# A change to a kernel

A Trainium2 kernel in raw Bass. Each change is traced through the code before it is run; then its result is given, and at the end why.

## The inputs

The reference program's inputs, by name, type and shape:

~~~text
L0_attn_x: float32 [8, 1024, 256]
L0_attn_W_attn: float32 [768, 256]
L0_attn_b_attn: float32 [768]
L0_attn_W_proj: float32 [256, 256]
L0_attn_b_proj: float32 [256]
L0_attn_rel_emb: float32 [32, 16]
L0_ffn_in_proj_w: float32 [768, 256]
L0_ffn_in_proj_b: float32 [768]
L0_ffn_out_proj_w: float32 [256, 256]
L0_ffn_out_proj_b: float32 [256]
L0_ffn_ln1_g: float32 [256]
L0_ffn_ln1_b: float32 [256]
L0_ffn_ln2_g: float32 [256]
L0_ffn_ln2_b: float32 [256]
L0_ffn_wg: float32 [256, 8]
L0_ffn_w1: float32 [8, 256, 1024]
L0_ffn_b1: float32 [8, 1024]
L0_ffn_w2: float32 [8, 1024, 256]
L0_ffn_b2: float32 [8, 256]
~~~

## The kernel

This version passes the check below. Parts that the changes do not touch are left out, as marked.

~~~python
from contextlib import ExitStack
import numpy as np
import concourse.bass as bass
from concourse import mybir
F32 = mybir.dt.float32
BF16 = mybir.dt.bfloat16
I32 = mybir.dt.int32
U32 = mybir.dt.uint32
ALU = mybir.AluOpType
ACT = mybir.ActivationFunctionType
AX = mybir.AxisListType
P = 128
B, T, C = 8, 1024, 256
S = B * T
KB = C // P
TILES = S // P
GT = 4
GW = GT * P
# ... lines 19 to 22 left out
NE = 8
FF = 1024
CAP = S // NE
AH = 16
AD = C // AH
HG = 4
# ... lines 29 to 39 left out
class Core:
    def __init__(self, nc, ctx):
        self.nc, self.ctx = nc, ctx
        self.ps = ctx.enter_context(nc.psum_tensor("banks", [P, 8, 512], F32))
        self.indirect = [ctx.enter_context(nc.semaphore(f"indirect{i}")) for i in range(16)]
    def keep(self, name, shape, dt=F32):
        return self.ctx.enter_context(self.nc.sbuf_tensor(name, shape, dt))
class Phase(ExitStack):
    def __init__(self, core, name):
        super().__init__()
        self.core, self.name, self.sems = core, name, []
    def sb(self, name, shape, dt=F32):
        return self.enter_context(self.core.nc.sbuf_tensor(f"{self.name}_{name}", shape, dt))
    def sem(self, name):
        sem = self.enter_context(self.core.nc.semaphore(f"{self.name}_{name}"))
        self.sems.append(sem)
        return sem
# ... lines 57 to 59 left out
    def _clear(self):
        for sem in self.sems:
            self.core.nc.gpsimd.sem_clear(sem)
        self.core.nc.all_engine_barrier()
def wait_apart(eng, sem, value):
    eng.wait_ge(sem, value)
    if not isinstance(value, int):
        eng.nop(nofuse=True)
def row_bcast(ap_1d, n):
    return bass.AP(tensor=ap_1d.tensor, offset=ap_1d.offset, ap=[[0, P], [1, n]])
# ... lines 70 to 74 left out
            body(it * 2 + u, u)
    for g in range(count - hi, count):
        body(g, g % 2)
def under(g, k):
# ... lines 79 to 85 stand in the diff
    core.identb = core.keep("identb", [P, P], BF16)
    core.mask = core.keep("mask", [P, 4 * P], BF16)
    core.before = core.keep("before", [P, P])
    core.ones = core.keep("ones", [P, P])
    core.winT = core.keep("winT", [P, KB, 3 * C])
    core.woutT = core.keep("woutT", [P, KB, C])
    core.wattnT = core.keep("wattnT", [P, KB, 3 * C])
    core.wprojT = core.keep("wprojT", [P, KB, C])
    core.wg = core.keep("wg", [P, KB, NE])
    core.rows = {k: core.keep("row_" + k, [P, C]) for k in
                 ("ffn_v", "ffn_out", "ln1_g", "ln1_b", "ln2_g", "ln2_b", "attn_v", "proj")}
    core.ffn_qk_b = core.keep("ffn_qk_b", [P, 4])
    core.attn_qk_b = core.keep("attn_qk_b", [P, 4])
# ... lines 99 to 104 stand in the diff
    with Phase(core, "const") as ph:
# ... lines 106 to 120 stand in the diff
        line = ph.sb("line", [AH, 2, 3 * P])
        zero = ph.sb("zero", [AH, P])
# ... lines 123 to 130 stand in the diff
        for m in range(6):
            jobs.append((m, core.winT, m * P))
        for m in range(2):
            jobs.append((6 + m, core.woutT, m * P))
        for m in range(6):
            jobs.append((8 + m, core.wattnT, m * P))
        for m in range(2):
            jobs.append((14 + m, core.wprojT, m * P))
        block = ph.block()
        @block.sync
        def _(sp):
            for k, (name, at, n) in enumerate((("L0_ffn_in_proj_w", 0, 6), ("L0_ffn_out_proj_w", 6, 2),
                                               ("L0_attn_W_attn", 8, 6), ("L0_attn_W_proj", 14, 2))):
                sp.dma_start(wraw[:, at:at + n, :], d[name].rearrange("(m p) c -> p m c", p=P)).then_inc(s_w, 16)
            with nc.allow_non_contiguous_dma("small transposed loads"):
                sp.dma_start(embT[:, :], d["L0_attn_rel_emb"].rearrange("b h -> h b")).then_inc(s_emb, 16)
                sp.dma_start(core.ffn_qk_b[:, :], d["L0_ffn_in_proj_b"][0:2 * C].rearrange("(j p) -> p j", p=P)).then_inc(s_emb, 16)
                sp.dma_start(core.attn_qk_b[:, :], d["L0_attn_b_attn"][0:2 * C].rearrange("(j p) -> p j", p=P)).then_inc(s_emb, 16)
            sp.dma_start(b1raw[:, :], d["L0_ffn_b1"].rearrange("e (k p) -> (e k) p", p=P)).then_inc(s_b1, 16)
            sp.wait_ge(s_linesb, 2)
            sp.dma_start(relrow, line[:, :, :]).then_inc(s_line, 16)
            sp.wait_ge(s_line, 16)
            for way in range(2):
# ... lines 154 to 171 stand in the diff
            nc.gpsimd.memset(core.ones[:, :], 1.0).then_inc(s_pool, 1)
            pool.wait_ge(s_pool, 2)
            nc.gpsimd.affine_select(out=core.ident[:, :], in_=core.ident[:, :], compare_op=ALU.not_equal, fill=1.0,
                                    base=0, pattern=[[-1, P]], channel_multiplier=1).then_inc(s_ident, 1)
            nc.gpsimd.affine_select(out=core.before[:, :], in_=core.ones[:, :], compare_op=ALU.is_gt, fill=0.0,
                                    base=0, pattern=[[1, P]], channel_multiplier=-1).then_inc(s_pool, 1)
            nc.gpsimd.iota(col[:, :], pattern=[[1, P]], base=P, channel_multiplier=-1).then_inc(s_ident, 1)
            nc.gpsimd.memset(flip[:, :], 0.0).then_inc(s_pool, 1)
            pool.wait_ge(s_pool, 4)
            nc.gpsimd.affine_select(out=flip[:, :], in_=flip[:, :], compare_op=ALU.not_equal, fill=1.0,
                                    base=1 - P, pattern=[[1, P]], channel_multiplier=1).then_inc(s_flip, 1)
            nc.gpsimd.memset(core.mhalf[:, :], -0.5).then_inc(s_pool, 1)
        @block.vector
        def _(dve):
# ... lines 186 to 191 left out
            dve.wait_ge(s_emb, 48)
            link(nc.vector.tensor_scalar(rel[:, :], embT[:, :], -1.0, embT[:, NBUCKET - 1:NBUCKET], ALU.mult, ALU.add))
            for j, (b, lo) in enumerate(order):
                hi = order[j + 1][1] if j + 1 < len(order) else 2 * P
                w, at = hi - lo, 2 * P - hi
                while w:
                    step = min(w, P)
                    nc.vector.tensor_scalar(line[:, 0, at:at + step], zero[:, 0:step], rel[:, b:b + 1], None, ALU.add)
                    at, w = at + step, w - step
                w, at = hi - lo + (hi == 2 * P), P - 1 + lo
                while w:
                    step = min(w, P)
                    nc.vector.tensor_scalar(line[:, 1, at:at + step], zero[:, 0:step], rel[:, b:b + 1], None, ALU.add)
                    at, w = at + step, w - step
            nc.vector.memset(line[:, 1, 0:P - 1], BIG).then_inc(s_linesb, 1)
            nc.vector.memset(line[:, 0, 2 * P:3 * P], BIG).then_inc(s_linesb, 1)
# ... lines 208 to 210 left out
            link(nc.vector.tensor_copy(colf[:, :], coli[:, :]))
            for h in range(FH):
                link(nc.vector.tensor_scalar(core.mask[:, h * P:(h + 1) * P], colf[:, :], 1.0, -BIG, ALU.min, ALU.mult))
            dve.wait_ge(s_rows, 16 * 9)
# ... lines 215 to 235 stand in the diff
            for dst, src, n in (("ffn_v", d["L0_ffn_in_proj_b"][2 * C:3 * C], C), ("ffn_out", d["L0_ffn_out_proj_b"], C),
                                ("ln1_g", d["L0_ffn_ln1_g"], C), ("ln1_b", d["L0_ffn_ln1_b"], C),
# ... lines 238 to 255 stand in the diff
            pe.wait_ge(s_w, 64)
            for i, (slot, _, _) in enumerate(jobs):
                if i >= 4:
                    pe.wait_ge(s_tsb, i - 3)
                for k in range(KB):
                    mm = nc.tensor.transpose(core.ps[:, i % 4, k * P:(k + 1) * P], wraw[:, slot, k * P:(k + 1) * P],
                                             core.ident[:, :])
# ... lines 263 to 281 stand in the diff
    rowsg = rows.rearrange("(p t) c -> p t c", p=P)
    with Phase(core, name) as ph:
        xin = ph.sb("xin", [P, 2, GT, C])
# ... lines 285 to 304 left out
        s_load = [ph.sem("load0"), ph.sem("load1")]
        s_store = [ph.sem("store0"), ph.sem("store1")]
        s_ahead = [ph.sem("ahead0"), ph.sem("ahead1")]
        s_xb = ph.sem("xb")
        (s_xst, s_xmv, s_xve, s_xrs, s_xn, s_xres, s_xTps, s_xTsb, s_qkps, s_qsb, s_ksb, s_vps, s_vsb,
         s_sps, s_negm, s_exp, s_rinv, s_pn, s_pTps, s_pTsb, s_ops, s_osb, s_yps, s_res, s_yst, s_ymv, s_yve, s_yrs,
         s_yn, s_ymul, s_y1, s_gx, s_lgps, s_lgT, s_lgtr, s_lgsb, s_kz, s_seed) = (ph.sem(x) for x in (
# ... lines 312 to 314 left out
        s_back, s_wback, s_cols, s_gh, s_sums, s_zeros, s_centred, s_gps, s_gate = (ph.sem(x) for x in (
            "back", "wback", "cols", "gh", "sums", "zeros", "centred", "gps", "gate"))
        bank = [core.ps[:, i, :] for i in range(8)]
# ... lines 318 to 323 left out
        def _(sp):
# ... lines 325 to 348 left out
        def _(pe):
# ... lines 350 to 549 left out
        def _(act):
# ... lines 551 to 639 left out
        def _(dve):
# ... lines 641 to 694 left out
            def q_out(n, u, j):
# ... lines 696 to 698 left out
                nc.vector.tensor_scalar(qT[:, u, j, :], bank[QK], core.ffn_qk_b[:, j:j + 1], FD ** -0.5,
                                        ALU.add, ALU.mult).then_inc(s_qsb, 1)
            def v_out(n, u, h):
# ... lines 702 to 704 left out
                nc.vector.tensor_tensor(vv[:, u, 2 * h:2 * h + 2, :], bank[VY].rearrange("p (t c) -> p t c", t=2),
                                        over(core.rows["ffn_v"][:, :], 2, 1), ALU.add).then_inc(s_vsb, 1)
# ... lines 707 to 711 left out
            def logits_out(n):
                dve.wait_ge(s_lgtr, n + 1)
                dve.wait_ge(s_yrs, n + 1)
                for t in range(GT):
                    at = GW // 2 + (t % 2 * 2 + t // 2) * NE
# ... lines 717 to 721 left out
            def gate_weights():
# ... lines 723 to 731 left out
                for i in range(2):
                    for k in range(KB):
                        nc.vector.tensor_scalar(gh[:, k, i * NE:(i + 1) * NE], core.wg[:, k, :], cols[:, 2 * i + k:2 * i + k + 1],
                                                None, ALU.mult).then_inc(s_gh, 1)
# ... lines 736 to 797 left out
        def _(pool):
# ... lines 799 to 806 left out
            def y_scale(n, u):
                pool.wait_ge(s_yn, n + 1)
                nc.gpsimd.tensor_tensor(y1[:, u, :, :], y1[:, u, :, :], over(core.rows["ln1_g"][:, :], GT, 1),
                                        ALU.mult).then_inc(s_ymul, 1)
# ... lines 811 to 849 left out
def tail(core, name, logits, rows, d, w12d, b12d, out, turn):
    nc = core.nc
    FB = FF // P
    CT = TILES // NG * 2
    MINE = (2, 5)
    with Phase(core, name) as ph:
        def tile(n, *shape, dt=F32):
            return ph.sb(n, [P, *shape], dt)
        mx, se, first, keep, loc, rank, drop, dscan, t2, t3 = (tile(n, TILES) for n in (
            "mx", "se", "first", "keep", "loc", "rank", "drop", "dscan", "t2", "t3"))
# ... lines 860 to 862 left out
        def lent(k, *shape):
            n, k = int(np.prod(shape)), int(k * ROWS)
            names = "abc"[:len(shape)]
            return flat[:, k:k + n].rearrange(f"p ({' '.join(names)}) -> p {' '.join(names)}", **dict(zip(names, shape)))
        CHUNKS = TILES // CT
# ... lines 868 to 875 stand in the diff
        ei = tile("ei", NE, dt=I32)
        rowtot = tile("rowtot", NE + 1)
        base = tile("base", NE + 1)
        s_dve, s_iota, s_dif, s_ex, s_rt, s_base, s_drt, s_dbase = (ph.sem(x) for x in (
# ... lines 880 to 883 left out
        s_zero = ph.sem("zero")
# ... lines 885 to 887 left out
        s_ib, s_ni, s_onb, s_ona, s_onm, s_ong, s_invps, s_inv = (ph.sem(x) for x in (
            "ib", "ni", "onb", "ona", "onm", "ong", "invps", "inv"))
        w12 = ph.sb("w12", [P, KB, NE * C])
        b12 = ph.sb("b12", [P, NE * C])
        s_w = ph.sem("w")
        y1 = ph.sb("y1", [P, 2, GT, C])
# ... lines 894 to 901 stand in the diff
        s_got, s_sent = core.indirect[0:2], core.indirect[2]
        got0, sent0 = turn * 16 * TILES // 2, turn * 16 * TILES
        s_tps, s_tsb, s_zps, s_sum, s_st, s_mv, s_ve, s_sd, s_inv2, s_rs, s_norm, s_scaled, s_fin, s_marked, s_seed = (
            ph.sem(x) for x in ("tps", "tsb", "zps", "sum", "st", "mv", "ve", "sd", "inv2", "rs", "norm", "scaled", "fin",
                                "marked", "seed"))
        gnow = ph.sb("gnow", [P, 2, GT])
        s_gnow, s_mine, s_y1 = ph.sem("gnow"), ph.sem("mine"), ph.sem("y1")
        bank = [core.ps[:, i, :] for i in range(8)]
# ... lines 910 to 921 left out
        def _(sp):
            def load_w1(e):
                if e >= 2:
# ... lines 925 to 947 stand in the diff
        @block.gpsimd
        def _(pool):
            nc.gpsimd.iota(ei[:, :], pattern=[[1, NE]], base=0, channel_multiplier=0).then_inc(s_iota, 1)
# ... lines 951 to 953 left out
            def gather(n):
                if n >= 2:
                    got(pool, n - 2, n % 2)
                for t in range(GT):
                    i = n * GT + t
                    pool.indirect_dma_start(xs[:, n, t, :], None, rows,
                                            bass.IndirectOffsetOnAxis(ap=inv[:, i:i + 1], axis=0)
# ... lines 961 to 968 stand in the diff
                for t in range(GT):
                    i = n * GT + t
                    pool.indirect_dma_start(out, bass.IndirectOffsetOnAxis(ap=inv[:, i:i + 1], axis=0),
# ... lines 972 to 974 left out
        def _(act):
            act.wait_ge(s_dif, 1)
            nc.scalar.activation(ex[:, :, :], dif[:, :, :], ACT.Exp).then_inc(s_ex, 1)
            def turned(e):
                for q in range(4):
                    act.wait_ge(s_etps, e * 4 + q + 1)
                    if e >= 2:
                        act.wait_ge(s_w12ps, e - 1)
                    nc.scalar.copy(w1T[e % 2][:, 2 * q:2 * q + 2, :], bank[q].rearrange("p (f c) -> p f c", f=2)
                                   ).then_inc(s_etsb, 1)
            def w12_out(e):
                act.wait_ge(s_w12ps, e + 1)
                nc.scalar.copy(w12[:, :, e * C:(e + 1) * C], bank[4 + e % 2].rearrange("p (k c) -> p k c", k=KB)
                               ).then_inc(s_w12sb, 1)
# ... lines 989 to 999 left out
            def place(n, u):
                got(act, n, u)
                if not under(n, 2):
                    act.wait_ge(s_tps, 2 * n - 2)
                act.nop(nofuse=True)
                nc.scalar.copy(y1[:, u, :, :], all_rows(n, 0, C)).then_inc(s_y1, 1)
            def xT_out(n, u):
                for k in range(KB):
                    act.wait_ge(s_tps, 2 * n + k + 1)
                    if not under(n, 2):
                        act.wait_ge(s_zps, 2 * n - 2)
                    nc.scalar.copy(xT[:, u, k, :], bank[2 * u + k]).then_inc(s_tsb, 1)
            def seeds(n, u):
                for h in range(2):
                    if not under(n, 2):
                        wait_apart(act, s_sum, 2 * n - 3 + h)
                    nc.scalar.copy(bank[4 + 2 * u + h].rearrange("p (t c) -> p t c", t=2),
                                   over(b12[:, expert(n, u)], 2, 1)).then_inc(s_seed, 1)
# ... lines 1018 to 1038 left out
            act.wait_ge(s_w, 32 if turn else 16)
# ... lines 1040 to 1058 left out
        def _(pe):
            def turn_w1(e):
                pe.wait_ge(s_w1[e % 2], e // 2 * 16 + 16)
                for q in range(4):
                    if e:
                        pe.wait_ge(s_etsb, e * 4 - 3 + q)
                    for fb in range(2 * q, 2 * q + 2):
                        for k in range(KB):
                            at = (fb % 2 * KB + k) * P
                            mm = nc.tensor.transpose(bank[q][:, at:at + P], w1[e % 2][:, k, fb * P:(fb + 1) * P],
                                                     core.ident[:, :])
# ... lines 1070 to 1082 stand in the diff
                nc.tensor.matmul(bank[6][:, 0:NE], core.before[:, :], rowtot[:, 0:NE], start=True, stop=True)
                nc.tensor.matmul(bank[6][:, NE:2 * NE], core.ones[:, :], rowtot[:, 0:NE], start=True, stop=True).then_inc(s_base, 1)
            def dropped():
                pe.wait_ge(s_drt, 1)
                nc.tensor.matmul(bank[6][:, 2 * NE:2 * NE + 1], core.before[:, :], rowtot[:, NE:NE + 1], start=True, stop=True
                                 ).then_inc(s_dbase, 1)
            def inverse():
                for q in range(CHUNKS):
# ... lines 1091 to 1093 left out
                    else:
                        pe.wait_ge(s_ong, q + 1 - sum(m < q for m in MINE))
                    for k in range(CT):
                        i = q * CT + k
# ... lines 1098 to 1103 stand in the diff
                dropped()
                turn_w1(1)
                product(0)
                turn_w1(2)
                inverse()
                for e in range(1, NE):
# ... lines 1110 to 1116 stand in the diff
                inverse()
                pe.wait_ge(s_w, 32)
            pe.wait_ge(s_inv, 1)
            for i in range(4):
                mm = nc.tensor.matmul(bank[4 + i], core.ones[:, :], w12[:, 0, 0:2 * C], start=True, stop=True)
                mm.then_inc(s_marked, 1)
            def transposes(n, u):
                pe.wait_ge(s_y1, n + 1)
                if not under(n, 2):
                    pe.wait_ge(s_tsb, 2 * n - 2)
                for k in range(KB):
# ... lines 1128 to 1130 left out
                    mm.then_inc(s_tps, 1)
            def products(n, u):
                pe.wait_ge(s_tsb, 2 * n + 2)
# ... lines 1134 to 1149 left out
        def _(dve):
# ... lines 1151 to 1203 left out
            link(V.scalar_tensor_tensor(out=t3[:, :], in0=first[:, :], scalar=float(CAP), in1=loc[:, :],
                                        op0=ALU.mult, op1=ALU.add))
            link(V.tensor_tensor(t3[:, :], t3[:, :], keep[:, :], ALU.mult))
# ... lines 1207 to 1216 left out
            for q in range(CHUNKS):
                at = slice(q * CT, (q + 1) * CT)
                V.tensor_tensor(ona[:, q, :, TILES:2 * TILES], over(af[:, at], TILES, 2),
                                over(ib_f[:, 0:TILES], CT, 1), ALU.is_equal).then_inc(s_ona, 1)
                V.tensor_tensor(onb[:, q, :, :], over(bf[:, at], P, 2), over(ib_f[:, :], CT, 1),
                                ALU.is_equal).then_inc(s_onb, 1)
                dve.wait_ge(s_ona, q + 1)
                V.tensor_tensor(ona[:, q, :, 0:TILES], ona[:, q, :, TILES:2 * TILES], over(number[:, at], TILES, 2),
                                ALU.mult).then_inc(s_onm, 1)
                if q in MINE:
                    dve.wait_ge(s_onm, q + 1)
                    V.tensor_tensor(ona[:, q, :, TILES:2 * TILES], ona[:, q, :, TILES:2 * TILES], over(gate[:, at], TILES, 2),
                                    ALU.mult).then_inc(s_mine, 1)
# ... lines 1230 to 1235 stand in the diff
                nc.vector.tensor_copy(gnow[:, u, :], gates[:, bass.ds(n * GT, GT)]).then_inc(s_gnow, 1)
                wait_apart(dve, s_gnow, n + 1)
                for h in range(2):
                    if h:
                        wait_apart(dve, s_zps, 2 * n + 2)
                    for t in (2 * h, 2 * h + 1):
                        ins = nc.vector.scalar_tensor_tensor(
                            out=row(n, t, 0, C), in0=bank[4 + 2 * u + h][:, (t % 2) * C:(t % 2 + 1) * C],
                            scalar=gnow[:, u, t:t + 1], in1=row(n, t, 0, C), op0=ALU.mult, op1=ALU.add)
# ... lines 1245 to 1255 left out
            def factors(n, u):
# ... lines 1257 to 1261 left out
                nc.vector.scalar_tensor_tensor(out=nb[:, u, :], in0=mv[:, u, :, 0], scalar=-1.0,
                                               in1=rs[:, u, :], op0=ALU.mult, op1=ALU.mult).then_inc(s_rs, 1)
            def scale(n):
                wait_apart(dve, s_norm, n + 1)
                nc.vector.tensor_tensor(all_rows(n, 0, C), all_rows(n, 0, C), over(core.rows["ln2_g"][:, :], GT, 1),
                                        ALU.mult).then_inc(s_scaled, 1)
# ... lines 1268 to 1279 left out
def attention_qkv(core, x, qd, kd, vall):
    nc = core.nc
    rows = x.rearrange("(g t p) c -> g p t c", p=P, t=GT)
    with Phase(core, "qkv") as ph:
# ... lines 1284 to 1288 left out
        s_load = [ph.sem("load0"), ph.sem("load1")]
        s_store = [ph.sem(f"store{j}") for j in range(4)]
        (s_xst, s_xmv, s_xve, s_xrs, s_xn, s_tps, s_tsb0, s_tsb1, s_qkps, s_f, s_hi, s_r, s_mid, s_lo, s_vps, s_vsb) = (
            ph.sem(x) for x in ("xst", "xmv", "xve", "xrs", "xn", "tps", "tsb0", "tsb1", "qkps", "f", "hi", "r",
                                "mid", "lo", "vps", "vsb"))
        bank = [core.ps[:, i, :] for i in range(8)]
        QK, V = (2, 3, 6, 7), (4, 5)
# ... lines 1296 to 1299 left out
        def _(sp):
            def load(n, u):
                if not under(n, 2):
                    sp.wait_ge(s_tps, 2 * (n - 1))
# ... lines 1304 to 1318 left out
        def _(pe):
            def transposes(n, u):
# ... lines 1321 to 1324 left out
                for k in range(KB):
# ... lines 1326 to 1328 left out
                    mm.then_inc(s_tps, 1)
# ... lines 1330 to 1353 left out
        def _(act):
            def xT_out(n, u):
                act.wait_ge(s_tps, 2 * n + 1)
# ... lines 1357 to 1379 left out
        def _(dve):
# ... lines 1381 to 1397 left out
            def value(n, j):
# ... lines 1399 to 1401 left out
                nc.vector.tensor_scalar(f[:, j, :], bank[QK[j]], core.attn_qk_b[:, j:j + 1],
                                        -(AD ** -0.5) if j < 2 else 1.0, ALU.add, ALU.mult).then_inc(s_f, 1)
# ... lines 1404 to 1406 left out
            def xT_out(n, u):
                dve.wait_ge(s_tps, 2 * n + 2)
# ... lines 1409 to 1441 left out
        def _(pool):
# ... lines 1443 to 1480 left out
def attention_core(core, qd, kd, neard, neardT, lowd, vall):
# ... lines 1482 to 1493 left out
    TILE = [(g, i, *GROUPS[g][i]) for g in range(NGR) for i in range(TILES_OF[g])]
# ... lines 1495 to 1502 left out
    def step_cost(s):
        half, _, ii = step(s)
# ... lines 1505 to 1514 left out
    SEQ = [x for t in range(NT) for x in
           [("step", s, t) for s in STEPS_AT[t]] + [("turn", half, t) for half in range(2) if t == TURN_AT[half]]]
    ROUND = len(SEQ)
    with Phase(core, "attn") as ph:
# ... lines 1519 to 1530 left out
        s_load = [ph.sem(f"load{i}") for i in range(3)]
        s_bT = [ph.sem(f"bT{i}") for i in range(3)]
        s_near = [ph.sem(f"near{hh}") for hh in range(HG)]
        s_part = [ph.sem("part0"), ph.sem("part1")]
        s_lowd = [ph.sem("lowd0"), ph.sem("lowd1")]
        s_row = [ph.sem("row0"), ph.sem("row1")]
        s_fin = [ph.sem("fin0"), ph.sem("fin1")]
        (s_vz, s_one, s_vb, s_bz, s_lz, s_S, s_low, s_lowT, s_chain, s_ST, s_exp, s_PV, s_Osb, s_Y, s_rinv,
         s_marked, s_seed) = (
            ph.sem(x) for x in ("vz", "one", "vb", "bz", "lz", "S", "low", "lowT", "chain", "ST", "exp", "PV", "Osb",
# ... lines 1541 to 1553 left out
        def _(sp):
# ... lines 1555 to 1570 left out
            def near(n):
                for hh in range(HG):
                    if not under(n, 1):
                        sp.wait_ge(s_low, STEPS * (n - 1) + STEPS // 2 + (hh + 1) * HALF)
                    sp.dma_start(bias[:, hh, T - 2 * P:T], neard[bass.ds(n % NHG * HG + hh, 1), :, :].rearrange(
                        "h p k -> p (h k)")).then_inc(s_near[hh], 16)
            def rows(n, u, half):
# ... lines 1578 to 1603 left out
        def _(pe):
            def free(n, k):
                for m, at in [(n, x) for x in range(k - 2, -1, -2)] + [(n - 1, x) for x in range(ROUND - 2 + k % 2, -1, -2)]:
# ... lines 1607 to 1609 left out
                    kind, x, _ = SEQ[at]
# ... lines 1611 to 1626 left out
            def tile(n, u, t):
                _, _, half, near, pieces = TILE[t]
# ... lines 1629 to 1636 left out
                at = 0
# ... lines 1638 to 1644 left out
            def weigh_v(n, u, g):
# ... lines 1646 to 1652 left out
                for i in range(TILES_OF[g]):
                    at = 0
# ... lines 1655 to 1699 left out
        def _(act):
            def seed(n, u, t):
# ... lines 1702 to 1706 left out
                near = biasT[:, u, pieces[0][0], :]
# ... lines 1708 to 1710 left out
                else:
                    nc.scalar.copy(tbank[t % 3][:, 3 * P:4 * P], bias[:, 0, 0:P])
                    nc.scalar.copy(tbank[t % 3][:, 0:3 * P], near).then_inc(s_seed, 1)
            def exps(n, u, t):
                g, i, _, _, pieces = TILE[t]
# ... lines 1716 to 1745 left out
        def _(dve):
            def minimum(n, s, k):
                half, hh, ii = step(s)
                i = half * HALF + ii
                if s < HALF * HG and ii == 0:
                    dve.wait_ge(s_near[hh], 16 * n + 16)
# ... lines 1752 to 1763 left out
            def finish(n, half, k):
# ... lines 1765 to 1768 left out
                nc.vector.tensor_tensor(
# ... lines 1770 to 1772 left out
                    over(rinv[:, half, :, :].rearrange("p i h -> p (i h)"), AD, 2), ALU.mult).then_inc(s_fin[half], 1)
# ... lines 1774 to 1795 left out
        def _(pool):
# ... lines 1797 to 1801 left out
            def parts(n, half):
# ... lines 1803 to 1806 left out
                nc.gpsimd.tensor_copy(lowp[:, half, 0, :], lowT[:, half, :]).then_inc(s_chain, 1)
                wait_apart(pool, s_chain, count + 1)
                nc.gpsimd.tensor_tensor(lowr[:, half, :], lowT[:, half, :], lowp[:, half, 0, :],
                                        ALU.subtract).then_inc(s_chain, 1)
                wait_apart(pool, s_chain, count + 2)
                nc.gpsimd.tensor_copy(lowp[:, half, 1, :], lowr[:, half, :]).then_inc(s_chain, 1)
                wait_apart(pool, s_chain, count + 3)
# ... lines 1814 to 1830 left out
def attention_out(core, x, vall, out):
    nc = core.nc
    rows, outs = (a.rearrange("(g t p) c -> g p t c", p=P, t=GT) for a in (x, out))
    with Phase(core, "proj") as ph:
# ... lines 1835 to 1837 left out
        s_load = [ph.sem("load0"), ph.sem("load1")]
        s_store = [ph.sem("store0"), ph.sem("store1")]
        s_y, s_xb, s_tps, s_tsb0, s_tsb1, s_ops, s_osb = (ph.sem(x) for x in (
            "y", "xb", "tps", "tsb0", "tsb1", "ops", "osb"))
        bank = [core.ps[:, i, :] for i in range(8)]
        block = ph.block()
        @block.sync
        def _(sp):
# ... lines 1846 to 1852 left out
        def _(pool):
            def body(n, u):
                if not under(n, 2):
                    pool.wait_ge(s_tps, 2 * (n - 1))
# ... lines 1857 to 1861 left out
        def _(pe):
            def transposes(n, u):
# ... lines 1864 to 1867 left out
                for k in range(KB):
# ... lines 1869 to 1871 left out
                    mm.then_inc(s_tps, 1)
# ... lines 1873 to 1889 left out
        def _(act):
            def yT_out(n, u):
                act.wait_ge(s_tps, 2 * n + 1)
# ... lines 1893 to 1904 left out
        def _(dve):
            def yT_out(n, u):
                dve.wait_ge(s_tps, 2 * n + 2)
                nc.vector.tensor_copy(yT[:, u, 1, :], bank[2 * u + 1]).then_inc(s_tsb1, 1)
            yT_out(0, 0)
            def body(n, u):
# ... lines 1911 to 1913 left out
                nc.vector.tensor_tensor(xr[:, u, :, :], xr[:, u, :, :], over(core.rows["proj"][:, :], GT, 1),
# ... lines 1915 to 1922 left out
def ffn(core, name, x, rows, d, w12d, b12d, out, turn):
    with Phase(core, name) as ph:
        logits = ph.sb("logits", [P, TILES, NE])
        ffn_attention(core, name + "_a", x, rows, logits, turn == 0)
        tail(core, name + "_t", logits, rows, d, w12d, b12d, out, turn)
def macaron(nc, d, out):
# ... lines 1929 to 1933 left out
    rows = scratch("rows", (S, 2 * C))
    w12d, b12d = scratch("w12d", (P, KB * NE * C)), scratch("b12d", (P, NE * C))
    qd, kd = (scratch(n, (B * C, 3, T), BF16) for n in ("qparts", "kparts"))
    relrow = scratch("relrow", (AH, 2, 3 * P))
    neard = scratch("neard", (AH, P, 2 * P))
    neardT = scratch("neardT", (AH, P, 3 * P))
# ... lines 1940 to 1946 stand in the diff
            attention_qkv(core, x1, qd, kd, vall)
            attention_core(core, qd, kd, neard, neardT, lowd, vall)
            attention_out(core, x1, vall, x2)
        ffn(core, "ffn2", x2, rows, d, w12d, b12d, y, 1)
_INS = ["L0_attn_x", "L0_attn_W_attn", "L0_attn_b_attn", "L0_attn_W_proj", "L0_attn_b_proj", "L0_attn_rel_emb",
        "L0_ffn_in_proj_w", "L0_ffn_in_proj_b", "L0_ffn_out_proj_w", "L0_ffn_out_proj_b", "L0_ffn_ln1_g",
        "L0_ffn_ln1_b", "L0_ffn_ln2_g", "L0_ffn_ln2_b", "L0_ffn_wg", "L0_ffn_w1", "L0_ffn_b1", "L0_ffn_w2",
        "L0_ffn_b2"]
# ... lines 1955 to 1971 left out
~~~

## The check

Each version is built for the chip and then run in the instruction-level simulator with its race detector on. The run must end, and the outputs must be finite and agree with the reference within bounds. A version can fail by a data race, a semaphore race, a deadlock, NaN or inf, wrong values, a read of memory that it has not written, or a refusal by the build. The simulator fills memory that was never written with NaN and refuses most reads of bytes that still belong to an earlier tile. The race detector takes semaphore waits and drains, with what follows from them, as order. Queue order serves between TensorE's matmuls and transposes, except in the row-tile case below; on another engine it does not order a compute instruction's write after an earlier compute instruction's read, whatever the distance. It also counts as data races, when nothing orders them, two engines on one PSUM bank and 32-partition quadrant, reads included; two matmuls from different row tiles of one tiling mode into one bank and quadrant; and two Pool instructions in which different Q7 cores both read or both write the same 16 partitions, the cores being counted from each operand's start partition. A wait on an engine's compute instruction covers its earlier compute instructions. Most reads of SBUF or PSUM bytes last written under another tensor's name are refused, padding included.

## Change 1, to the kernel above

~~~diff
--- before.py
+++ after.py
@@ -79,7 +79,7 @@
     return isinstance(g, int) and g < k
 def over(ap, count, at):
     return ap.unsqueeze(at).to_broadcast(list(ap.shape[:at]) + [count] + list(ap.shape[at:]))
-def prepare(core, d, relrow, neard, neardT, b12d):
+def prepare(core, d, relrow, neard, neardT):
     nc = core.nc
     FB = FF // P
     core.ident = core.keep("ident", [P, P])
@@ -99,6 +99,7 @@
     core.mhalf = core.keep("mhalf", [P, GT])
     core.gatew = core.keep("gatew", [P, 2 * KB, 32])
     core.gate_in, core.gate_row = core.keep("gate_in", [P, 1]), core.keep("gate_row", [P, NE])
+    core.b1T = core.keep("b1T", [P, NE * FB])
     core.fourth = core.keep("fourth", [P, 2 * NE])
     starts = bucket_starts()
     order = [(b, s) for b, s in enumerate(starts) if s is not None]
@@ -106,15 +107,9 @@
         wraw = ph.sb("wraw", [P, 16, C])
         hankel = ph.sb("hankel", [P, 2 * AH, 2 * P])
         toeplitz = hankel
-        w2 = ph.sb("w2", [P, NE, FB, C])
         b1raw = ph.sb("b1raw", [NE * FB, P])
-        b1T = ph.sb("b1T", [P, NE * FB])
-        acc = ph.sb("acc", [P, NE, C])
-        b2r = ph.sb("b2r", [P, NE * C])
-        b12 = ph.sb("b12", [P, NE * C])
-        s_ew = [ph.sem(f"ew{i}") for i in range(NE)]
-        s_b2, s_b1, s_chain, s_acc, s_b12ps, s_b12sb, s_kept, s_b1ps, s_b1sb = (
-            ph.sem(x) for x in ("b2", "b1", "chain", "acc", "b12ps", "b12sb", "kept", "b1ps", "b1sb"))
+        s_near = [ph.sem("near0"), ph.sem("near1")]
+        s_b1, s_b1ps, s_b1sb, s_teven, s_todd = (ph.sem(x) for x in ("b1", "b1ps", "b1sb", "teven", "todd"))
         flip = ph.sb("flip", [P, P])
         embT = ph.sb("embT", [AH, NBUCKET])
         rel = ph.sb("rel", [AH, NBUCKET])
@@ -123,8 +118,8 @@
         col = ph.sb("col", [P, P], I32)
         coli = ph.sb("coli", [P, P], I32)
         colf = ph.sb("colf", [P, P])
-        s_w, s_emb, s_rows, s_line, s_near, s_neard, s_flip = (
-            ph.sem(x) for x in ("w", "emb", "rows", "line", "near", "neard", "flip"))
+        s_w, s_emb, s_rows, s_line, s_neard, s_flip = (
+            ph.sem(x) for x in ("w", "emb", "rows", "line", "neard", "flip"))
         s_pool, s_dve, s_ident, s_tps, s_tsb, s_linesb = (
             ph.sem(x) for x in ("pool", "dve", "ident", "tps", "tsb", "linesb"))
         jobs = []
@@ -154,18 +149,17 @@
                 for at in range(0, AH, AH // 4):
                     src = bass.AP(tensor=relrow.tensor, offset=(at * 2 + way) * 3 * P,
                                   ap=[[1, P], [2 * 3 * P, AH // 4], [1, 2 * P]])
-                    sp.dma_start(hankel[:, way * AH + at:way * AH + at + AH // 4, :], src).then_inc(s_near, 16)
-            sp.wait_ge(s_tsb, len(jobs) + AH // 2)
+                    sp.dma_start(hankel[:, way * AH + at:way * AH + at + AH // 4, :], src).then_inc(s_near[way], 16)
+            sp.wait_ge(s_teven, AH // 4)
+            sp.wait_ge(s_todd, AH // 4)
             sp.dma_start(neard.rearrange("h p k -> p h k"), toeplitz[:, 0:AH, :]).then_inc(s_neard, 16)
-            sp.wait_ge(s_tsb, len(jobs) + AH)
+            sp.wait_ge(s_teven, AH // 2)
+            sp.wait_ge(s_todd, AH // 2)
             for at, w in ((0, 2 * P), (2 * P, P)):
                 sp.dma_start(neardT[:, :, at:at + w].rearrange("h p k -> p h k"), toeplitz[:, AH:2 * AH, 0:w]
                              ).then_inc(s_neard, 16)
-            sp.wait_ge(s_b12sb, NE)
-            sp.dma_start(b12d, b12[:, :]).then_inc(s_kept, 16)
             sp.wait_ge(s_neard, 48)
             sp.wait_ge(s_rows, 16 * 9)
-            sp.wait_ge(s_kept, 16)
         @block.gpsimd
         def _(pool):
             nc.gpsimd.memset(core.ident[:, :], 0.0).then_inc(s_pool, 1)
@@ -215,21 +209,12 @@
             link(nc.vector.tensor_scalar(core.rows["ln2_g"][:, :], core.rows["ln2_g"][:, :], 0.5, None, ALU.mult))
             link(nc.vector.tensor_scalar(core.rows["ln2_b"][:, :], core.rows["ln2_b"][:, :], 0.5, None, ALU.mult))
             dve.wait_ge(s_b1ps, 1)
-            nc.vector.tensor_copy(b1T[:, :], core.ps[:, 7, 0:NE * FB]).then_inc(s_b1sb, 1)
-            dve.wait_ge(s_b1sb, 1)
-            for e in range(NE):
-                dve.wait_ge(s_ew[e], 16)
-                nc.vector.tensor_scalar(acc[:, e, :], w2[:, e, 0, :], b1T[:, e * FB:e * FB + 1], None, ALU.mult).then_inc(s_chain, 1)
-                for fb in range(1, FB):
-                    dve.wait_ge(s_chain, e * (FB - 1) + fb)
-                    nc.vector.scalar_tensor_tensor(out=acc[:, e, :], in0=w2[:, e, fb, :], scalar=b1T[:, e * FB + fb:e * FB + fb + 1],
-                                                   in1=acc[:, e, :], op0=ALU.mult, op1=ALU.add
-                                                   ).then_inc(s_chain if fb < FB - 1 else s_acc, 1)
-            dve.wait_ge(s_b2, 16)
-            for e in range(0, NE, 2):
-                dve.wait_ge(s_b12ps, e + 2)
-                nc.vector.tensor_tensor(b12[:, e * C:(e + 2) * C], core.ps[:, 4 + e // 2 % 2, :], b2r[:, e * C:(e + 2) * C],
-                                        ALU.add).then_inc(s_b12sb, 2)
+            nc.vector.tensor_copy(core.b1T[:, :], core.ps[:, 7, 0:NE * FB]).then_inc(s_b1sb, 1)
+            for i in range(len(jobs) + 1, len(jobs) + AH, 2):
+                dve.wait_ge(s_tps, i + 1)
+                h = 2 * (i - len(jobs))
+                nc.vector.tensor_copy(toeplitz[:, h:h + 2, :], core.ps[:, i % 4, :].rearrange(
+                    "p (h k) -> p h k", h=2)).then_inc(s_todd, 1)
         @block.scalar
         def _(act):
             act.dma_start(core.wg[:, :, :], d["L0_ffn_wg"].rearrange("(k p) e -> p k e", p=P)).then_inc(s_rows, 16)
@@ -238,18 +223,15 @@
                                 ("ln2_g", d["L0_ffn_ln2_g"], C), ("ln2_b", d["L0_ffn_ln2_b"], C),
                                 ("attn_v", d["L0_attn_b_attn"][2 * C:3 * C], C), ("proj", d["L0_attn_b_proj"], C)):
                 act.dma_start(core.rows[dst][:, :], row_bcast(src, n)).then_inc(s_rows, 16)
-            for e in range(NE):
-                act.dma_start(w2[:, e, :, :], d["L0_ffn_w2"][e, :, :].rearrange("(k p) c -> p k c", p=P)).then_inc(s_ew[e], 16)
-            act.dma_start(b2r[:, :], row_bcast(d["L0_ffn_b2"].rearrange("e c -> (e c)"), NE * C)).then_inc(s_b2, 16)
             for i, (_, dst, at) in enumerate(jobs):
                 act.wait_ge(s_tps, i + 1)
                 nc.scalar.copy(dst[:, :, at:at + P],
                                core.ps[:, i % 4, 0:KB * P].rearrange("p (k c) -> p k c", k=KB)).then_inc(s_tsb, 1)
-            for i in range(len(jobs), len(jobs) + AH):
+            for i in range(len(jobs), len(jobs) + AH, 2):
                 act.wait_ge(s_tps, i + 1)
                 h = 2 * (i - len(jobs))
                 nc.scalar.copy(toeplitz[:, h:h + 2, :], core.ps[:, i % 4, :].rearrange("p (h k) -> p h k", h=2)
-                               ).then_inc(s_tsb, 1)
+                               ).then_inc(s_teven, 1)
         @block.tensor
         def _(pe):
             pe.wait_ge(s_ident, 1)
@@ -263,19 +245,16 @@
                 mm.then_inc(s_tps, 1)
             pe.wait_ge(s_b1, 16)
             nc.tensor.transpose(core.ps[:, 7, 0:NE * FB], b1raw[:, :], core.ident[0:NE * FB, 0:NE * FB]).then_inc(s_b1ps, 1)
+            pe.wait_ge(s_tsb, len(jobs))
             pe.wait_ge(s_flip, 1)
-            pe.wait_ge(s_near, 16 * 8)
-            for i in range(len(jobs), len(jobs) + AH):
-                pe.wait_ge(s_tsb, i - 3)
-                h = 2 * (i - len(jobs))
+            for j in range(AH):
+                i, h = len(jobs) + j, 2 * j
+                if j % (AH // 2) == 0:
+                    pe.wait_ge(s_near[j // (AH // 2)], 64)
+                if j >= 4:
+                    pe.wait_ge((s_teven, s_todd)[j % 2], j // 2 - 1)
                 nc.tensor.matmul(core.ps[:, i % 4, :], flip[:, :], hankel[:, h:h + 2, :], start=True,
                                  stop=True).then_inc(s_tps, 1)
-            for e in range(NE):
-                pe.wait_ge(s_acc, e + 1)
-                if e >= 4 and e % 2 == 0:
-                    pe.wait_ge(s_b12sb, e - 2)
-                nc.tensor.matmul(core.ps[:, 4 + e // 2 % 2, e % 2 * C:(e % 2 + 1) * C], core.ones[:, :], acc[:, e, :],
-                                 start=True, stop=True).then_inc(s_b12ps, 1)
 def ffn_attention(core, name, x, rows, logits, first):
     nc = core.nc
     xg = x.rearrange("(p t) c -> p (t c)", p=P)
@@ -868,8 +847,8 @@
         onb, ona = lent(0, CHUNKS, CT, P), lent(4, CHUNKS, CT, 2 * TILES)
         dif, ex, cand = (lent(8 + i / 4, TILES, NE) for i in range(3))
         hot, scan, a3, b3 = (lent(9 + i / 4, NE, TILES) for i in range(4))
-        w1 = [lent(12 + i, KB, FF) for i in range(2)]
-        w2 = [lent(14 + i, FB, C) for i in range(2)]
+        w1 = [lent(10 + i, KB, FF) for i in range(2)]
+        w2 = [lent(12 + i, FB, C) for i in range(4)]
         onest = tile("onest", TILES)
         eidx, ebase, tot, cnt, free, fend, fbeg, off = (tile(n, NE) for n in (
             "eidx", "ebase", "tot", "cnt", "free", "fend", "fbeg", "off"))
@@ -894,8 +873,10 @@
         xT = ph.sb("xT", [P, 2, KB, GW])
         w1T = [y1[:, :, :, :].rearrange("p u t c -> p (u t) c"),
                xT[:, :, :, :].rearrange("p u k (h c) -> p (u k h) c", c=C)]
-        s_w1, s_w2 = ([ph.sem(f"{x}_{i}") for i in range(2)] for x in ("w1", "w2"))
-        s_etps, s_etsb, s_w12ps, s_w12sb, s_kept = (ph.sem(x) for x in ("etps", "etsb", "w12ps", "w12sb", "kept"))
+        acc = ph.sb("acc", [P, 2, C])
+        s_w1, s_w2 = [ph.sem(f"w1_{i}") for i in range(2)], [ph.sem(f"w2_{i}") for i in range(4)]
+        s_etps, s_etsb, s_w12ps, s_w12sb, s_kept, s_chain, s_acc, s_b12ps, s_b12sb = (ph.sem(x) for x in (
+            "etps", "etsb", "w12ps", "w12sb", "kept", "chain", "acc", "b12ps", "b12sb"))
         st = ph.sb("st", [P, GT, 6])
         mv, ve, rs, nb = (ph.sb(n, s) for n, s in (("mv", [P, 2, GT, 2]), ("ve", [P, 2, GT]),
                                                    ("rs", [P, 2, GT]), ("nb", [P, 2, GT])))
@@ -925,23 +906,28 @@
                     sp.wait_ge(s_etps, 4 * (e - 1))
                 sp.dma_start(w1[e % 2], d["L0_ffn_w1"][e, :, :].rearrange("(k p) f -> p k f", p=P)).then_inc(s_w1[e % 2], 16)
             def load_w2(e):
-                if e >= 2:
-                    sp.wait_ge(s_w12ps, e - 1)
-                sp.dma_start(w2[e % 2], d["L0_ffn_w2"][e, :, :].rearrange("(k p) c -> p k c", p=P)).then_inc(s_w2[e % 2], 16)
+                if e >= 4:
+                    sp.wait_ge(s_w12ps, e - 3)
+                    sp.wait_ge(s_acc, e - 3)
+                sp.dma_start(w2[e % 4], d["L0_ffn_w2"][e, :, :].rearrange("(k p) c -> p k c", p=P)).then_inc(s_w2[e % 4], 16)
             if turn == 0:
                 load_w1(0)
                 load_w1(1)
                 load_w2(0)
+                load_w1(2)
                 load_w2(1)
-                load_w1(2)
-                sp.dma_start(b12[:, :], b12d).then_inc(s_w, 16)
-                for e in range(2, NE):
-                    if e + 1 < NE:
-                        load_w1(e + 1)
+                load_w2(2)
+                load_w1(3)
+                load_w2(3)
+                sp.dma_start(b12[:, :], row_bcast(d["L0_ffn_b2"].rearrange("e c -> (e c)"), NE * C)).then_inc(s_w, 16)
+                for e in range(4, NE):
+                    load_w1(e)
                     load_w2(e)
                 sp.wait_ge(s_w12sb, NE)
                 sp.dma_start(w12d, w12[:, :, :].rearrange("p k c -> p (k c)")).then_inc(s_kept, 16)
-                sp.wait_ge(s_kept, 16)
+                sp.wait_ge(s_b12sb, NE)
+                sp.dma_start(b12d, b12[:, :]).then_inc(s_kept, 16)
+                sp.wait_ge(s_kept, 32)
             else:
                 sp.dma_start(w12[:, :, :].rearrange("p k c -> p (k c)"), w12d).then_inc(s_w, 16)
                 sp.dma_start(b12[:, :], b12d).then_inc(s_w, 16)
@@ -961,8 +947,11 @@
                                             ).then_inc(s_got[n % 2], 16)
             pool.wait_ge(s_inv, 1)
             for n in range(NG):
-                if turn == 0 and n == 12:
-                    pool.wait_ge(s_w12ps, NE)
+                if turn == 0 and n in (10, 11):
+                    pool.wait_ge(s_etps, 4 * (n - 3))
+                if turn == 0 and n >= 12:
+                    pool.wait_ge(s_w12ps, n - 7)
+                    pool.wait_ge(s_acc, n - 7)
                 gather(n)
             for n in range(NG):
                 pool.wait_ge(s_fin, n + 1)
@@ -1070,13 +1059,13 @@
                     mm.then_inc(s_etps, 1)
             def product(e):
                 pe.wait_ge(s_etsb, e * 4 + 4)
-                pe.wait_ge(s_w2[e % 2], e // 2 * 16 + 16)
+                pe.wait_ge(s_w2[e % 4], e // 4 * 16 + 16)
                 if e >= 2:
                     pe.wait_ge(s_w12sb, e - 1)
                 for k in range(KB):
                     for fb in range(FB):
                         mm = nc.tensor.matmul(bank[4 + e % 2][:, k * C:(k + 1) * C], w1T[e % 2][:, fb, k * P:(k + 1) * P],
-                                              w2[e % 2][:, fb, :], start=(fb == 0), stop=(fb == FB - 1))
+                                              w2[e % 4][:, fb, :], start=(fb == 0), stop=(fb == FB - 1))
                 mm.then_inc(s_w12ps, 1)
             def counts():
                 pe.wait_ge(s_rt, 1)
@@ -1098,6 +1087,11 @@
                         mm = nc.tensor.matmul(bank[7][:, 0:2 * TILES], onb[:, q, k, :], ona[:, q, k, :],
                                               start=(i == 0), stop=(i == TILES - 1))
                 mm.then_inc(s_invps, 1)
+            def bias_sum(e):
+                pe.wait_ge(s_acc, e + 1)
+                if e:
+                    pe.wait_ge(s_b12sb, e)
+                nc.tensor.matmul(bank[6][:, 0:C], core.ones[:, :], acc[:, e % 2, :], start=True, stop=True).then_inc(s_b12ps, 1)
             if turn == 0:
                 counts()
                 turn_w1(0)
@@ -1110,7 +1104,10 @@
                     product(e)
                     if e + 2 < NE:
                         turn_w1(e + 2)
+                    bias_sum(e - 1)
+                bias_sum(NE - 1)
                 pe.wait_ge(s_w12sb, NE)
+                pe.wait_ge(s_b12sb, NE)
             else:
                 counts()
                 dropped()
@@ -1230,6 +1227,29 @@
             dve.wait_ge(s_invps, 1)
             V.tensor_copy(gates[:, :], bank[7][:, TILES:2 * TILES])
             V.tensor_copy(inv[:, :], bank[7][:, 0:TILES]).then_inc(s_inv, 1)
+            def bias_out(e):
+                dve.wait_ge(s_b12ps, e + 1)
+                V.tensor_tensor(b12[:, e * C:(e + 1) * C], bank[6][:, 0:C], b12[:, e * C:(e + 1) * C], ALU.add).then_inc(s_b12sb, 1)
+            def bias_product(e):
+                if e < 4:
+                    dve.wait_ge(s_w2[e], 16)
+                else:
+                    dve.wait_ge(s_w2[e % 4], 32)
+                if e >= 2:
+                    dve.wait_ge(s_b12ps, e - 1)
+                V.tensor_scalar(acc[:, e % 2, :], w2[e % 4][:, 0, :], core.b1T[:, e * FB:e * FB + 1], None, ALU.mult).then_inc(s_chain, 1)
+                for fb in range(1, FB):
+                    dve.wait_ge(s_chain, e * (FB - 1) + fb)
+                    V.scalar_tensor_tensor(out=acc[:, e % 2, :], in0=w2[e % 4][:, fb, :],
+                                           scalar=core.b1T[:, e * FB + fb:e * FB + fb + 1], in1=acc[:, e % 2, :],
+                                           op0=ALU.mult, op1=ALU.add).then_inc(s_chain if fb < FB - 1 else s_acc, 1)
+            if turn == 0:
+                dve.wait_ge(s_w, 16)
+                for e in range(NE):
+                    bias_product(e)
+                    if e:
+                        bias_out(e - 1)
+                bias_out(NE - 1)
             def sums(n, u):
                 got(dve, n, u)
                 wait_apart(dve, s_zps, 2 * n + 1)
@@ -1940,7 +1960,7 @@
     lowd = scratch("lowd", (2 * B * NHG, LOW_PARTS, HG * T // 2), BF16)
     with ExitStack() as ctx:
         core = Core(nc, ctx)
-        prepare(core, d, relrow, neard, neardT, b12d)
+        prepare(core, d, relrow, neard, neardT)
         ffn(core, "ffn1", x, rows, d, w12d, b12d, x1, 0)
         with Phase(core, "attention") as ph:
             vall = ph.sb("vall", [P, B * NHG, QB, HG * AD])
~~~

### Trace

**Step 1. Hunks in order.**
- `prepare` loses `b12d`, and `core.b1T` [P, 64] is kept for the whole kernel.
- The const phase loses `w2`, `acc`, `b2r`, `b12` and their semaphores. `s_near` becomes a pair, and `s_teven` and `s_todd` are new.
- SP counts `s_near[way]` and waits on the new pair. The `b12d` store goes.
- DVE copies b1T and evacuates the odd Toeplitz products. ACT evacuates the even ones.
- PE issues 16 products over banks 0 to 3 with new waits.
- In `tail`, `w1` moves to groups 10 and 11, and `w2` gets four slots at 12 to 15.
- `acc` [P, 2, C] and `s_chain`, `s_acc`, `s_b12ps`, `s_b12sb` are new.
- SP has a new load order, a broadcast load of b2 into `b12`, and a `b12d` store.
- Pool waits before gathers 10 to 15.
- PE gets `w2[e % 4]` and `bias_sum` in bank 6. DVE gets `bias_product` and `bias_out`.

**Step 2. Toeplitz products.** There are 6+2+6+2 = 16 jobs, so i = 16+j uses bank j%4. PE first waits `s_tsb` 16, which empties banks 0 to 3. At j=4 it waits `s_teven` 1 (j=0 copied, bank 0). At j=5 it waits `s_todd` 1 (j=1, bank 1). At j=10 it waits `s_teven` 4 (j=6, bank 2), and at j=15 `s_todd` 6 (j=11, bank 3). Each bank is emptied by one engine only, so the counts match.

**Step 3. In-place hankel.** Could a copy overwrite rows still unread or still arriving? Product j reads rows 2j and 2j+1, and its copy waits `s_tps` i+1. Way 0 fills rows 0 to 15 by four DMAs, 64 in all, waited at j=0. Way 1 fills 16 to 31, waited at j=8. Rows being filled and rows being overwritten are disjoint. SP stores rows 0 to 15 after 4 even and 4 odd copies, which are j=0 to 7, and the rest after 8 and 8.

**Step 4. DVE order in const.** DVE waits `s_b1ps` after its row work, then `s_tps` 18, 20, up to 32. PE signals b1 before product j=0 and needs no odd copy before j=5. The hankel load needs `s_linesb`, raised earlier by DVE. No cycle forms. The b1T copy lies before the last `s_todd` increment that SP awaits, so it is covered although nobody waits `s_b1sb`.

**Step 5. Arena placement.** `rows` is (S, 2*C), so one group holds 4·512 = 2048 floats. `onb` takes groups 0 to 3 and `ona` 4 to 7. `dif`, `ex`, `cand` take 8 to 8.75, and `hot` to `b3` take 9 to 10. `w1` (2·1024) fills 10 and 11, and `w2` (8·256) fills 12 to 15. The printed `lent` calls show no overlap. The definition of ROWS is left out, but the offsets agree with this size.

**Step 6. Gathers over weights.** n=10 waits `s_etps` 28, the end of `turn_w1(6)`, the last reader of `w1[0]`. n=11 waits 32, for e=7. n=12 waits `s_w12ps` 5 and `s_acc` 5, so both readers of e=4 in `w2[0]` are done. n=15 waits 8 and 8. Each last reader had waited for its load, so the load is ordered too.

**Step 7. Slot reuse by SP.** Load 4 waits product 0 and `s_acc` 1, and load 7 waits 4 and 4. `s_w2[0]` can pass 16 only after PE and DVE have passed their waits for 16, since both counters prove it. PE waits 16 for e<4 and 32 after, and DVE does the same. `load_w1(3)` waits `s_etps` 8, meaning `turn_w1(1)` is done and slot 1 is free.

**Step 8. Is there a deadlock?** DVE enters the bias work after `s_inv`, which needs `inverse()`. PE reaches `inverse()` after `turn_w1(2)`, needing loads w1(0), w1(1), w1(2) and w2(0) only. The b12 load follows w1(3), which needs only `turn_w1(1)`. PE then runs product 1, turn 3, `bias_sum(0)` (needs acc 1). Product 2 and turn 4 need w1(4), issued after `s_etps` 12. `bias_sum(1)` needs acc 2 and `s_b12sb` 1; DVE runs product 0, product 1, out 0, then product 2 on `s_b12ps` 1. At the late end, turn 7 needs w1(7), behind load_w2(6), which needs `s_w12ps` 3 and `s_acc` 3. PE has by then finished product 5 and `bias_sum(3)`. Load w2(7) needs 4 and 4, also met. After the loop `bias_sum(7)` needs acc 8 and b12sb 7, both supplied. The chain moves.

**Step 9. DVE accumulation.** Per expert `s_chain` rises by 1+6 = 7 and `s_acc` by 1. For e=0 the waits are 1 to 7; for e=7 they are 50 to 56, all exact. The Trainium skill warns that a VectorE read after write needs a semaphore, and each link has one. Overwriting `acc[0]` at e=2 waits `s_b12ps` 1, so PE has read it. `core.b1T` was written under that name in the const phase, before the phase's barrier. All operands are fp32 in SBUF starting at partition 0, except bank 6 as the single PSUM input of `bias_out`.

**Step 10. Bank 6.** Could `bias_sum(0)` meet DVE still reading counts or drops? It waits `s_acc` 1, which DVE raises after those reads. `bias_sum(e)` waits `s_b12sb` e, so no write overlaps a DVE read. The marking matmuls into banks 4 to 7 follow `pe.wait_ge(s_b12sb, NE)`. Bank 7's readers finish before `s_inv`. The `inverse()` accumulation has bank 7 alone.

**Step 11. b12 readers.** DVE waits `s_w` 16 before its in-place add. ACT seeds from `b12`; its printed wait is `s_w` 16, which alone would not cover the add. The marking matmuls come after `s_b12sb` 8, so a wait on `s_marked` would cover it. That ACT wait would stand in left-out lines; a seed has to follow marking, but this cannot be checked. SP stores `b12d` after 8 and waits `s_kept` 32, the sum of both stores. Turn 1 reads `b12d` afterwards.

**Step 12. Values and space.** ones·acc gives, in every partition, the sum over f of b1·w2, and b2 is added once per expert, as before. Tail grows by 2048 + 256 bytes. The printed large buffers total roughly 203 KiB with small tiles, against about 208 KiB; the unseen small tiles prevent a full total. It looks tight but likely fits.

**Step 13. Weighing.** No printed fault was found. The riskiest new access is gather 12 to 15 over `w2` while DVE still reads it, closed by `pool.wait_ge(s_acc, n - 7)`. What remains open is the ACT seed read of `b12` and the space total. The forecast is a pass.

Verdict before the run: it passes the check (chance of passing: 82 in 100).

### Result

The version passed the check. It also gave the right result on a Trainium2 chip.

## Why change 1 passed

A near version failed with a semaphore race:

~~~text
SemaphoreRace: PE (I-321) waits for semaphore $125 const_near >= 16, which can be met by SP (I-63) (incremented it to 16) and also by SP (I-70) (incremented it to 128): on hardware the wait may pass after either.
~~~

From that version to this one:

~~~diff
--- before.py
+++ after.py
@@ -109,4 +109,5 @@
         toeplitz = hankel
         b1raw = ph.sb("b1raw", [NE * FB, P])
+        s_near = [ph.sem("near0"), ph.sem("near1")]
         s_b1, s_b1ps, s_b1sb, s_teven, s_todd = (ph.sem(x) for x in ("b1", "b1ps", "b1sb", "teven", "todd"))
         flip = ph.sb("flip", [P, P])
@@ -118,6 +119,6 @@
         coli = ph.sb("coli", [P, P], I32)
         colf = ph.sb("colf", [P, P])
-        s_w, s_emb, s_rows, s_line, s_near, s_neard, s_flip = (
-            ph.sem(x) for x in ("w", "emb", "rows", "line", "near", "neard", "flip"))
+        s_w, s_emb, s_rows, s_line, s_neard, s_flip = (
+            ph.sem(x) for x in ("w", "emb", "rows", "line", "neard", "flip"))
         s_pool, s_dve, s_ident, s_tps, s_tsb, s_linesb = (
             ph.sem(x) for x in ("pool", "dve", "ident", "tps", "tsb", "linesb"))
@@ -149,5 +150,5 @@
                     src = bass.AP(tensor=relrow.tensor, offset=(at * 2 + way) * 3 * P,
                                   ap=[[1, P], [2 * 3 * P, AH // 4], [1, 2 * P]])
-                    sp.dma_start(hankel[:, way * AH + at:way * AH + at + AH // 4, :], src).then_inc(s_near, 16)
+                    sp.dma_start(hankel[:, way * AH + at:way * AH + at + AH // 4, :], src).then_inc(s_near[way], 16)
             sp.wait_ge(s_teven, AH // 4)
             sp.wait_ge(s_todd, AH // 4)
@@ -249,6 +250,6 @@
             for j in range(AH):
                 i, h = len(jobs) + j, 2 * j
-                if j % 2 == 0:
-                    pe.wait_ge(s_near, 16 * (j // 2 + 1))
+                if j % (AH // 2) == 0:
+                    pe.wait_ge(s_near[j // (AH // 2)], 64)
                 if j >= 4:
                     pe.wait_ge((s_teven, s_todd)[j % 2], j // 2 - 1)
~~~

The easiest place to break is the handover of `hankel` from SP's DMAs to PE's matmuls. SP issues eight DMAs without waiting between them, four per `way`, each adding 16 and filling four rows. Here each way has its own semaphore, and PE waits `pe.wait_ge(s_near[j // (AH // 2)], 64)` at j=0 and j=8. Since 4·16 = 64 is everything the four can add, the wait passes only when all have landed.

The near version put all eight on one `s_near`, total 128, and waited `16 * (j // 2 + 1)` at each even j. The message names its first wait, `const_near >= 16`: I-63 can meet it, but so can I-70, the DMA that takes the count to 128.

The rule behind the message, for DMAs in flight on one semaphore, is that an increment which a wait did not count must be ordered after the wait or after the increments that the wait counted; nothing orders I-70 in either way. The Trainium skill's DMA page gives the hardware reason: a DMA's increment arrives as up to 16 separate ones, and DMAs in flight on a shared semaphore can fill the count before the first has landed. The near version could therefore feed PE stale rows on the chip, which was not run.

The second reuse, `hankel` as `toeplitz`, is kept right by the `s_tps` waits before each copy.

The trace in hindsight. The forecast was right. Step 3 decided the point the near version broke: "by four DMAs, 64 in all, waited at j=0", and way 1 at j=8. It did not say why a smaller wait would fail, and step 13 ranked the gathers over `w2` as riskier.

A false step: step 8, "Product 2 and turn 4 need w1(4)". Only turn 4 needs it; product 2 uses the output of turn 2 and `w2[2]`. The conclusion stands.

Steps 5, 11 and 12 rested partly on left-out lines: ROWS, ACT's order before reading `b12`, and the small tiles. The pass settles that the space fits and that the checker finds the `b12` read ordered; which unseen line orders it stays unseen.

To carry over. When several DMAs in flight share a semaphore, check that each wait counts every increment on it that is ordered neither after the wait nor after the increments it counts; a per-DMA threshold that leaves such an increment out does not show which DMA has landed.
